# A change to a kernel

A Trainium2 kernel in raw Bass. Each change is traced through the code before it is run; then its result is given, and at the end why.

## The inputs

From the reference program:

~~~python
kernel_name = 'mk_adj_ffn_d1_adj_r2_1af256'
~~~

The reference program's inputs, by name, type and shape:

~~~text
x: float32 [8192, 128]
adj: float32 [8192, 8192]
L0_gnn_gcn_w: float32 [128, 128]
L0_gnn_gcn_b: float32 [128]
L0_gnn_ln_g: float32 [128]
L0_gnn_ln_b: float32 [128]
L0_gnn_w_in: float32 [128, 512]
L0_gnn_conv_w: float32 [256, 4]
L0_gnn_conv_b: float32 [256]
L0_gnn_w_xp: float32 [256, 40]
L0_gnn_w_dt: float32 [8, 256]
L0_gnn_b_dt: float32 [256]
L0_gnn_A_log: float32 [256, 16]
L0_gnn_D_skip: float32 [256]
L0_gnn_w_out: float32 [256, 128]
L0_ffn_W1: float32 [128, 512]
L0_ffn_b1: float32 [512]
L0_ffn_Wg: float32 [512, 8]
L0_ffn_bg: float32 [8]
L0_ffn_Wd: float32 [8, 512, 128]
L0_ffn_bd: float32 [8, 128]
~~~

## The kernel

This version passes the check below. Parts that the changes do not touch are left out, as marked.

~~~python
from contextlib import ExitStack
import concourse.bass as bass
from concourse import mybir
P = 128
T = 512
SLOTS = 16
GROUP = 2
RING = 4
BC_RING = 4
EPS = 1e-5
TAPS = 4
EXPERTS = 8
PICKS = 4
FLUSH = 5
REC = 2 * P + 2
OUT_SLOTS = (0, 10, 11, 12)
EVEN = (2,) * SLOTS
# ... lines 18 to 23 left out
LEAD = {0: (4, 3, 3, 3, 3, 3), 1: (4, 3, 2), 2: (3, 3), 3: (4,)}
FRONT = {0: (6, 6, 7, 7, 8, 8, 9, 10, 11, 12, 12, 13, 14, 15, 15, 15),
# ... lines 26 to 36 left out
EXP_LN_SET = "natural_log_exp_and_others"
COLS = {}
# ... lines 39 to 44 left out
def gnn_mamba_moe(nc, x_rows, x_cols, adj, vecs, consts, sel, gcn_w, w_in, w_xp, w_dt, w_out, W1, Wg, Wd, bd, out):
    J = x_rows.shape[1]
    N = x_cols.shape[1]
    TILES = N // T
    GROUPS = J // GROUP
    BLOCKS = T // P
    BATCHES = TILES - 4
    SPACE = EXPERTS * 2048
    AREAS, PARTS = 4, 8
    assert TILES % 2 == 0 and TILES >= 6 and GROUPS % RING == 0 and GROUP * GROUPS == J
    with ExitStack() as ctx:
# ... lines 56 to 69 left out
        negA = sb("negA", [P, 2, SLOTS])
# ... lines 71 to 84 left out
        rows_sb = sb("rows_sb", [2 * SLOTS, T])
        bc_ring = sb("bc_ring", [P, BC_RING, 2, T])
        bc_dram = nc.dram_tensor("bc_dram", (2, SLOTS, 2, T), F32)
# ... lines 88 to 90 left out
        state = sb("state", [P, 2, SLOTS])
# ... lines 92 to 128 left out
        absent = sb("absent", [P, FLUSH, PICKS])
        row_at = sb("row_at", [P, 2 + FLUSH, PICKS], U32)
        owner = sb("owner", [P, 2 + FLUSH, PICKS], U32)
        out_at = sb("out_at", [P, 2, PICKS], U32)
        got = sb("got", [P, 2, PICKS, REC])
# ... lines 134 to 138 left out
        def carve(first, n):
            return late_[:, first:first + n]
# ... lines 141 to 154 left out
        ps_e = bank("ps_e", 2)
        x_flat = x_rows.rearrange("p j c -> (p j) c")
        def vec(name, j=0, n=1):
            first = COLS[name][0] + j
            return vec_sb[:, first:first + n]
        def scratch(e, n):
            return (hidden, h_c)[e].rearrange("p a b n -> p (a b n)")[:, 0:n * P].rearrange("p (j d) -> p j d", d=P)
        def h_bank(k):
            return (ps_e[:, 0], ps_e[:, 1], ps_y[:, 0], ps_f[:, 1])[k]
        def lane_of(f):
            return ((front_a, H3, ps_f), (bt_sb, H2, ps_e))[f % 2]
        def rows_of(f):
            return (got[:, 0], got[:, 1], got_late[:, 0], got_late[:, 1], got[:, 0])[f]
# ... lines 168 to 206 left out
        bc_in = [sem(f"bc_in{k}", 16 * SLOTS // BC_RING) for k in range(BC_RING)]
# ... lines 208 to 210 left out
        decay_ready, inject_ready, scan_ready = (
            sem("decay_ready", SLOTS), sem("inject_ready", SLOTS), sem("scan_ready", SLOTS))
        hc_ready, state_ready, y_step = sem("hc_ready", SLOTS), sem("state_ready", SLOTS), sem("y_step", SLOTS)
        y_ready, wout_done, x_in, x1_ready = sem("y_ready"), sem("wout_done"), sem("x_in", 16), sem("x1_ready")
        stat_step = sem("stat_step", 2 * BLOCKS + 1)
        ln2_ready, rstd2_ready, xn_ready = sem("ln2_ready"), sem("rstd2_ready"), sem("xn_ready", BLOCKS)
        id_step = sem("id_step")
        xt_done, xt_ready = sem("xt_done"), sem("xt_ready")
        h_done, h_ready, logit_done = sem("h_done", 4), sem("h_ready", 4), sem("logit_done")
        gate_step, expo_ready, rank_done = sem("gate_step", 7), sem("expo_ready"), sem("rank_done")
        dest_step, scat_in = sem("dest_step", 5), sem("scat_in", 16 * BLOCKS)
        ctrl_step, flush_step = sem("ctrl_step", 10), sem("flush_step", 15)
        row_in, wd_in, out_in = ([sem(f"{n}{r}", 8 * PICKS) for r in range(2)] for n in ("row_in", "wd_in", "out_in"))
        bt_done, bt_ready = sem("bt_done"), sem("bt_ready")
        bh_done, bh_ready, by_done = sem("bh_done", 4), sem("bh_ready", 4), sem("by_done", PICKS)
        o_ready = sem("o_ready", PICKS + 1)
        row_late, wd_late_in = [sem(f"row_late{f}") for f in range(FLUSH)], [sem(f"wd_late{f}") for f in range(FLUSH)]
        dense_in, coef_ready, coef_t_done, coef_t_ready = (
            sem("dense_in"), sem("coef_ready"), sem("coef_t_done"), sem("coef_t_ready"))
        base_done, unit_done, sum_step, last_out = sem("base_done"), sem("unit_done"), sem("sum_step"), sem("last_out")
        class Count:
            def __init__(self, eng, i):
                self.eng, self.i = eng, i
            def value(self, s, d, n):
                v = (self.i + d) * PER[s.name] + n
                return v if v > 0 else None
            def landed(self, pair, d, r):
                self.wait(pair[r], d, 16 * PICKS - 8 * PICKS * r)
            def wait(self, s, d, n):
                v = self.value(s, d, n)
                if v is not None:
                    self.eng.wait_ge(s, v)
        def stages(i):
            live = lambda k: 0 <= k < TILES
            return dict(adjacency=live(i + 2), front=live(i + 1), mamba=live(i), ffn=live(i - 1), scatter=live(i - 2),
                        batch=0 <= i - 4 < BATCHES, late=0 <= i - 5 < BATCHES)
        def bodies(eng, body):
            for i in range(-2, TILES):
                body(i, i % 2, **stages(i))
        def groups_at(i, s):
            found, tile = [], i + 1
            for table in (LEAD, MAIN):
                counts = table.get(i, () if table is LEAD else SHARE)
                if 0 <= tile < TILES and counts:
                    first = GROUPS - sum(counts) if table is LEAD else 0
                    at = first + sum(counts[:s])
# ... lines 257 to 259 left out
        def next_state(s, mamba, front):
            if s + 1 < SLOTS:
                return ((0, s + 1),) if mamba else ()
# ... lines 263 to 265 left out
        def _(sp):
# ... lines 267 to 284 left out
            def load_rows(dst, slot, done):
                for j in range(PICKS):
                    first = sp.value_load(row_at[0:1, slot, j:j + 1], min_val=0, max_val=SPACE - EXPERTS * (P - 1) - 1)
                    sp.dma_start(dst[:, j], bins.ap()[bass.ds(first, P, EXPERTS)]).then_inc(done, 16)
# ... lines 289 to 293 left out
            def body(i, p, adjacency, front, mamba, ffn, scatter, batch, late):
                c = Count(sp, i)
                q = 1 - p
                if i == TILES - 2:
                    sp.wait_ge(adj_used, GROUPS * TILES)
                    sp.dma_start(wd_dense, Wd).then_inc(dense_in, 16)
                    sp.dma_start(bd_cells, bd[0:BLOCKS * EXPERTS].rearrange("p b c -> p (b c)")).then_inc(dense_in, 16)
                for s in range(SLOTS):
# ... lines 302 to 309 left out
                    if i in (1, 2, 3):
                        k = SLOTS * (i - 1) + s
                        for n in range(AREAS * PARTS * k // (3 * SLOTS), AREAS * PARTS * (k + 1) // (3 * SLOTS)):
# ... lines 313 to 320 left out
                    if s == 9 and batch:
                        for n in range(AREAS):
                            sp.wait_ge(zero_in[n], 16 * PARTS)
                        c.wait(ctrl_step, -4, 10)
                        c.wait(scat_in, -2, 16 * BLOCKS)
                        c.wait(o_ready, -6, PICKS + 1)
                        load_rows(got[:, p], p, row_in[p])
                    if s == 10 and batch:
                        sp.wait_ge(part_in, 16)
                        c.wait(by_done, -6, PICKS)
                        load_experts(wd_ring[:, p], p, wd_in[p])
                    if s == 13 and i == TILES - 1:
# ... lines 333 to 339 stand in the diff
                            dma.wait_op(x1_ready, used, "sem-ge")
                        dma.then_inc(x_in, 16)
            def late_rows(f):
                sp.wait_ge(flush_step, 15 * f + 15)
                load_rows(rows_of(f), 2 + f, row_late[f])
            def late_experts(f, d):
                if d is not None:
# ... lines 347 to 355 stand in the diff
            sp.wait_ge(o_ready, (BATCHES + 1) * (PICKS + 1))
            late_rows(4)
            late_experts(4, -3)
            sp.wait_ge(sum_step, 1 + 9 * BLOCKS)
            sp.dma_start(out[(TILES - 1) * T:, :].rearrange("(b p) c -> p b c", p=P), sums).then_inc(last_out, 16)
            for r in range(2):
                sp.wait_ge(out_in[r], 16 * PICKS * ((BATCHES + FLUSH + 1 - r) // 2))
            sp.wait_ge(last_out, 16)
        @block.gpsimd
        def _(pool):
# ... lines 366 to 375 left out
            def scatter_rows(q, b):
                nc.gpsimd.indirect_dma_start(
                    out=bins.ap(), out_offset=bass.IndirectOffsetOnAxis(ap=dest[:, b:b + 1], axis=0),
                    in_=rec[:, q, b], in_offset=None).then_inc(scat_in, 16)
            def scatter_out(r, j):
                nc.gpsimd.indirect_dma_start(
                    out=out, out_offset=bass.IndirectOffsetOnAxis(ap=out_at[:, r, j:j + 1], axis=0),
                    in_=o_sb[:, r, j], in_offset=None, bounds_check=N - 1, oob_is_err=False).then_inc(out_in[r], 16)
            def body(i, p, adjacency, front, mamba, ffn, scatter, batch, late):
# ... lines 385 to 392 stand in the diff
                            pool.wait_ge(zero_in[i - 2], 16 * PARTS)
# ... lines 394 to 403 stand in the diff
                            c.wait(inject_ready, d, t + 1)
                        c.wait(y_step, 0, s - 1)
# ... lines 406 to 426 stand in the diff
            part = J // 8
            for e in range(8):
                rows = slice(e * part, (e + 1) * part)
                act.dma_start(nodes[:, rows], x_rows[:, rows]).then_inc(node_in[e], 16)
            act.preload_act_table_set(EXP_LN_SET)
# ... lines 432 to 451 left out
            def logit_columns(c, front):
                c.wait(part_logits, -1, 1)
                if front:
                    c.wait(hn_ready, 1, 1)
                nc.scalar.activation(front_b[:], ps_y[:, 0], ACT.Identity, bias=bg_col[:, 0:1]).then_inc(cols_ready, 1)
            def body(i, p, adjacency, front, mamba, ffn, scatter, batch, late):
                c = Count(act, i)
                q = 1 - p
                fast = ffn and not front
                f = FRONT.get(i, range(SLOTS))
                def keep_state(s):
                    for d, t, live in ((0, s - 1, mamba), (-1, SLOTS - 1, ffn)):
# ... lines 464 to 466 left out
                def exp_decay(s):
                    for d, t in next_state(s, mamba, front):
# ... lines 469 to 474 left out
                def fetch_rows(s):
                    for d, t in ((0, s + 2), (1, s + 2 - SLOTS)):
                        if (mamba if d == 0 else front) and 0 <= t < SLOTS:
# ... lines 478 to 481 left out
                                          bc_dram.ap()[p if d == 0 else q, t:t + 1].broadcast_to([P, 2, T])
                                          ).then_inc(bc_in[t % BC_RING], 16)
# ... lines 484 to 490 stand in the diff
                        c.wait(adj_used, 1, GROUPS)
                        c.wait(xz_done, 1, 0)
# ... lines 493 to 506 left out
                    if ffn and s == (2 if fast else 4):
                        c.wait(stat_step, -1, 2 * BLOCKS)
                        nc.scalar.activation(rstd2[:], moments[:, :, 1], ACT.Ln, bias=eps_col[:, 0:1]
# ... lines 510 to 521 stand in the diff
                        c.wait(conv_step, 1, 0)
                        nc.scalar.copy(conv_in[:, :, 0:TAPS - 1], conv_in[:, :, T:T + TAPS - 1]
# ... lines 524 to 536 left out
                    if front and s == f[7]:
                        c.wait(y_ready, -1, 1)
                        for h in range(2):
# ... lines 540 to 546 stand in the diff
                        c.wait(conv_step, 1, 2 * (TAPS - 1))
# ... lines 548 to 559 stand in the diff
                        c.wait(rows_out, 1, 0)
                        nc.scalar.copy(rows_sb[:], ps_f[96:128, 0]).then_inc(rows_ready, 1)
                        c.wait(dt_done, 1, 0)
# ... lines 563 to 569 stand in the diff
                    if front and s == f[11]:
                        c.wait(wout_done, 0, 0)
                        if ffn:
                            c.wait(h_done, -1, 4)
# ... lines 574 to 579 left out
                    if front and s == f[12]:
                        for h in range(2):
                            c.wait(abs_ready, 1, h + 1)
                            nc.scalar.activation(soft[:, h], soft[:, h], ACT.Exp, scale=-1.0).then_inc(exp_ready, 1)
# ... lines 584 to 605 stand in the diff
                c.wait(bt_done, 0, 1)
                c.wait(bh_done, -2, 4)
                nc.scalar.copy(cols[:], bank[:, 0]).then_inc(bt_ready, 1)
            def gelu(f, ks):
                c = Count(act, BATCHES + f)
                _, hid, bank = lane_of(f)
                c.wait(by_done, -2, PICKS)
                for k in ks:
# ... lines 614 to 623 stand in the diff
            nc.scalar.activation(rstd2[:], rstd2[:], ACT.Exp, scale=-0.5).then_inc(rstd2_ready, 1)
            c.wait(stat_step, -1, 2 * BLOCKS + 1)
            for b in range(BLOCKS):
                nc.scalar.activation(xn_rows[:, 1, b], x1_rows[:, 1, b], ACT.Identity,
                                     bias=shift[:, b:b + 1], scale=rstd2[:, b:b + 1]).then_inc(xn_ready, 1)
            c.wait(xt_done, -1, 1)
            nc.scalar.copy(xn_cols, ps_y[:, 0]).then_inc(xt_ready, 1)
# ... lines 631 to 647 stand in the diff
                gelu(f, (2, 3))
        @block.vector
        def _(dve):
# ... lines 651 to 696 left out
            def control(c, d, r, flush):
                mark = flush_step if flush else ctrl_step
                def after(n):
                    if flush:
                        dve.wait_ge(flush_step, 15 * d + n)
                    else:
                        c.wait(ctrl_step, d, n)
# ... lines 704 to 738 left out
            def finish(c, d, r, rows, bank, f=None):
                c.landed(out_in, d - 2, r)
                if f is None:
                    nc.vector.tensor_copy(out_at[:, r], rows[:, :, REC - 1]).then_inc(o_ready, 1)
                else:
                    nc.vector.tensor_tensor(out_at[:, r], rows[:, :, REC - 1], absent[:, f], ALU.max
                                            ).then_inc(o_ready, 1)
                c.wait(by_done, d, PICKS)
                for j in range(PICKS):
# ... lines 748 to 753 stand in the diff
                counts = ps_y[:, 0, 0:BLOCKS * EXPERTS].rearrange("p (b e) -> p b e", b=BLOCKS)
                nc.vector.tensor_tensor(place[:], counts, over_blocks(tail[:]), ALU.add).then_inc(dest_step, 1)
                c.wait(dest_step, d, 1)
                nc.vector.tensor_tensor(place[:], place[:], pick_bf[:], ALU.mult).then_inc(dest_step, 1)
                c.wait(dest_step, d, 2)
                with nc.allow_low_precision(reason="one whole number and zeros are added"):
                    nc.vector.reduce_sum(dest[:], place[:], AX).then_inc(dest_step, 1)
                c.wait(dest_step, d, 3)
                nc.vector.tensor_scalar(dest[:], dest[:], SPACE - 1, None, ALU.bitwise_and
                                        ).then_inc(dest_step, 1)
                nc.vector.tensor_tensor(tail[:], ps_y[:, 0, BLOCKS * EXPERTS:(BLOCKS + 1) * EXPERTS], tail[:],
                                        ALU.add).then_inc(dest_step, 1)
            def residual(c, q):
                c.wait(wout_done, -1, 1)
                c.wait(x_in, -1, 16)
                c.wait(scat_in, -3, 16 * BLOCKS)
                nc.vector.tensor_tensor(x1_rows[:, q], ps_y[:, 0].rearrange("p (b c) -> p b c", b=BLOCKS),
                                        x_tile[:], ALU.add).then_inc(x1_ready, 1)
                c.wait(x1_ready, -1, 1)
                for b in range(BLOCKS):
                    nc.vector.bn_stats(stats[:, b], x1_rows[:, q, b]).then_inc(stat_step, 1)
                c.wait(stat_step, -1, BLOCKS)
                nc.vector.tensor_scalar_add(id_col[:, q], id_col[:, q], float(2 * T)).then_inc(id_step, 1)
                for b in range(BLOCKS):
                    nc.vector.bn_aggr(moments[:, b], stats[:, b]).then_inc(stat_step, 1)
            def norm_shift(c):
                c.wait(rstd2_ready, -1, 1)
                c.wait(xn_ready, -2, BLOCKS)
                nc.vector.scalar_tensor_tensor(out=shift[:], in0=moments[:, :, 0], scalar=-1.0, in1=rstd2[:],
                                               op0=ALU.mult, op1=ALU.mult).then_inc(stat_step, 1)
            def gated(c, q):
                t = SLOTS - 1
# ... lines 786 to 788 left out
                c.wait(y_step, -1, SLOTS)
                nc.vector.tensor_tensor(y_gated[:], y_sum[:], z_sb[:, q], ALU.mult).then_inc(y_ready, 1)
            def logits_below_max(c):
                c.wait(logit_done, -1, 1)
                c.wait(gate_step, -1, 0)
                sums_of = ps_y[:, 0, 0:BLOCKS * EXPERTS].rearrange("p (b e) -> p b e", b=BLOCKS)
                nc.vector.reduce_max(top[:, 0], sums_of, AX).then_inc(gate_step, 1)
                c.wait(gate_step, -1, 1)
                nc.vector.tensor_tensor(logit[:], sums_of, over_experts(top[:, 0]), ALU.subtract
                                        ).then_inc(gate_step, 1)
            def probability(c, q):
                c.wait(gate_step, -1, 2)
                nc.vector.scalar_tensor_tensor(out=pick[:], in0=logit[:], scalar=0.0,
                                               in1=over_blocks(vec("desc", 0, EXPERTS)), op0=ALU.is_ge,
                                               op1=ALU.mult).then_inc(gate_step, 1)
                c.wait(expo_ready, -1, 1)
                nc.vector.reduce_sum(top[:, 2], expo[:], AX).then_inc(gate_step, 1)
                c.wait(gate_step, -1, 3)
                nc.vector.reduce_max(top[:, 1], pick[:], AX).then_inc(gate_step, 1)
                c.wait(gate_step, -1, 4)
                nc.vector.reciprocal(prob_col[:, q], top[:, 2]).then_inc(gate_step, 1)
                c.wait(gate_step, -1, 5)
                c.wait(rank_done, -2, 1)
                nc.vector.tensor_tensor(pick_bf[:], over_blocks(vec("desc", 0, EXPERTS)),
                                        over_experts(top[:, 1]), ALU.is_equal).then_inc(gate_step, 1)
            def body(i, p, adjacency, front, mamba, ffn, scatter, batch, late):
                c = Count(dve, i)
                q = 1 - p
                fast = ffn and not front
                f = FRONT.get(i, range(SLOTS))
                for s in range(SLOTS):
                    if mamba:
# ... lines 821 to 827 left out
                                                                ALU.mult, ALU.add)
# ... lines 829 to 847 stand in the diff
                        nc.vector.tensor_tensor(front_a[:], ps_f[:, 0], front_b[:], ALU.mult).then_inc(hn_ready, 1)
# ... lines 849 to 852 left out
                    if ffn and s == 0:
                        gated(c, q)
                    if mamba and s == 1:
# ... lines 856 to 863 left out
                    if mamba and s > 1:
# ... lines 865 to 867 left out
                    if front and s == f[7]:
                        for k in range(1, TAPS):
                            for h in range(2):
# ... lines 871 to 873 left out
                                    c.wait(conv_step, 1, 2 * (k - 2) + h + 1)
# ... lines 875 to 885 stand in the diff
                        c.wait(inject_ready, 0, SLOTS)
# ... lines 887 to 890 left out
                    for d, t in next_state(s, mamba, front):
                        c.wait(dtu_ready, d, 1)
                        c.wait(bc_in[t % BC_RING], d, 16 * (t // BC_RING + 1))
                        c.wait(scan_ready, d, t)
# ... lines 895 to 906 stand in the diff
                for n in range(4):
                    e = 4 * half + n
                    at = 1 + 9 * b + e
                    dve.wait_ge(sum_step, max(at - 1, 1))
                    src, w = dense_bank(u % 3)[:, n * P:(n + 1) * P], coef[:, b, e:e + 1]
                    if e == 1:
                        step = nc.vector.tensor_scalar_mul(odd_sum, src, w)
                    else:
                        acc = odd_sum if e % 2 else sums[:, b]
                        step = nc.vector.scalar_tensor_tensor(out=acc, in0=src, scalar=w, in1=acc,
                                                              op0=ALU.mult, op1=ALU.add)
                    step.then_inc(sum_step, 1)
                if half:
                    dve.wait_ge(sum_step, 1 + 9 * b + 8)
# ... lines 921 to 952 stand in the diff
                for n, (stationary, moving) in enumerate(pairs):
# ... lines 954 to 960 left out
            def transpose(rows, bank):
                for j in range(PICKS):
                    last = nc.tensor.transpose(bank[:, j * P:(j + 1) * P], rows[:, j, 0:P], ident)
                last.then_inc(bt_done, 1)
# ... lines 965 to 969 left out
            def rank():
                flat = cells(pick_bf[:])
                n = BLOCKS * EXPERTS
                nc.tensor.matmul(ps_y[:, 0, 0:n], tri[:], flat, start=True, stop=False)
                for b in range(1, BLOCKS):
                    nc.tensor.matmul(ps_y[:, 0, b * EXPERTS:n], ones[:], flat[:, 0:n - b * EXPERTS],
                                     start=False, stop=(b == BLOCKS - 1))
                product(ps_y[:, 0, n:n + EXPERTS], [(ones[:], pick_bf[:, b]) for b in range(BLOCKS)]
                        ).then_inc(rank_done, 1)
# ... lines 979 to 996 left out
            def logit_parts_of(c):
                c.wait(h_ready, -1, 4)
                logit_parts()
            def body(i, p, adjacency, front, mamba, ffn, scatter, batch, late):
                c = Count(pe, i)
                q = 1 - p
                fast = ffn and not front
                f = FRONT.get(i, range(SLOTS))
                for s in range(SLOTS):
# ... lines 1006 to 1029 left out
                        product(ps_f[:, 1], [(mean, front_a[:])]).then_inc(var_done, 1)
                    if ffn and s == 2:
# ... lines 1032 to 1038 stand in the diff
                        c.wait(hn_ready, 1, 1)
                        for k in range(2):
                            product(ps_f[:, k], [(win_sb[:, k], front_a[:])]).then_inc(xz_done, 1)
                    if front and s == f[6]:
# ... lines 1043 to 1049 stand in the diff
                        for k in range(4):
                            if k == 3:
                                c.wait(xz_ready, 1 if front else 0, 4 if front else 0)
                            product(h_bank(k), [(w1_sb[:, k], xn_cols)]).then_inc(h_done, 1)
# ... lines 1054 to 1057 left out
                    if front and s == f[9]:
                        c.wait(low_ready, 1, 1)
                        if ffn:
                            c.wait(h_ready, -1, 1)
                        c.wait(rows_ready, 1, 1)
# ... lines 1063 to 1098 stand in the diff
                c.wait(bh_ready, -2, 4)
                c.wait(o_ready, -2, PICKS + 1)
                transpose(rows_of(f), lane_of(f)[2][:, 0])
            def hidden_units(f, ks):
                c = Count(pe, BATCHES + f)
                cols, _, bank = lane_of(f)
                c.wait(bt_ready, 0, 1)
                for k in ks:
                    if k > 1:
                        c.wait(bh_ready, 0, k - 1)
                    product(bank[:, 1 - k % 2], [(w1_sb[:, k], cols[:])]).then_inc(bh_done, 1)
            def expert(f):
                Count(pe, BATCHES + f).wait(bh_ready, 0, 4)
                pe.wait_ge(wd_late_in[f], 16 * PICKS)
                experts(lane_of(f)[1], experts_of(f), lane_of(f)[2][:, 1])
            def unit(u):
                b, half = u // 2, u % 2
                if u >= 3:
                    v = u - 3
                    pe.wait_ge(sum_step, 1 + 9 * (v // 2) + 4 * (v % 2) + 4)
# ... lines 1119 to 1169 stand in the diff
    import concourse.bacc as bacc
    from concourse.bass_utils import run_bass_kernel_spmd
    a = {k.replace("L0_", ""): np.asarray(v) for k, v in inputs.items()}
    x, adj = a["x"], a["adj"]
    N, D = x.shape
# ... lines 1175 to 1178 left out
    for name, v in (("gcn_b", a["gnn_gcn_b"][:, None]), ("ln_g", a["gnn_ln_g"][:, None]),
# ... lines 1180 to 1185 left out
        first, n = COLS[name]
        vecs[:, first:first + n] = v
# ... lines 1188 to 1195 left out
    for first in (0, 32, 64):
        w_xp[:, :, first:first + 8] = xp[:, :, 0:8]
        w_dt[first:first + 8] = a["gnn_w_dt"].reshape(8, 2, P)
# ... lines 1199 to 1219 left out
~~~

## The check

Each version is built for the chip and then run in the instruction-level simulator with its race detector on. The run must end, and the outputs must be finite and agree with the reference within bounds. A version can fail by a data race, a semaphore race, a deadlock, NaN or inf, wrong values, a read of memory that it has not written, or a refusal by the build. The simulator fills memory that was never written with NaN and refuses most reads of bytes that still belong to an earlier tile. The race detector takes semaphore waits and drains, with what follows from them, as order. Queue order serves between TensorE's matmuls and transposes, except in the row-tile case below; on another engine it does not order a compute instruction's write after an earlier compute instruction's read, whatever the distance. It also counts as data races, when nothing orders them, two engines on one PSUM bank and 32-partition quadrant, reads included; two matmuls from different row tiles of one tiling mode into one bank and quadrant; and two Pool instructions in which different Q7 cores both read or both write the same 16 partitions, the cores being counted from each operand's start partition. A wait on an engine's compute instruction covers its earlier compute instructions. Most reads of SBUF or PSUM bytes last written under another tensor's name are refused, padding included.

## Change 1, to the kernel above

~~~diff
--- before.py
+++ after.py
@@ -333,7 +333,11 @@
                         c.wait(scat_in, -1, 16 * BLOCKS)
                         late_rows(0)
                         late_experts(0, -2)
-                    if s == SLOTS - 1 and mamba:
+                    if s == 14 and i == TILES - 1:
+                        c.wait(o_ready, -4, PICKS + 1)
+                        late_rows(1)
+                        late_experts(1, -2)
+                    if s == (8 if ffn and not front else SLOTS - 1) and mamba:
                         used = c.value(x1_ready, 0, 0)
                         dma = sp.dma_start(x_tile[:], x_flat[i * T:(i + 1) * T, :].rearrange("(b p) c -> p b c", p=P))
                         if used is not None:
@@ -347,9 +351,7 @@
                     Count(sp, BATCHES + f).wait(by_done, d, PICKS)
                 load_experts(experts_of(f), 2 + f, wd_late_in[f])
             bodies(sp, body)
-            late_rows(1)
             late_rows(2)
-            late_experts(1, -2)
             late_experts(2, None)
             late_rows(3)
             late_experts(3, -3)
@@ -385,8 +387,9 @@
                 c = Count(pool, i)
                 q = 1 - p
                 fast = ffn and not front
+                out_slots = (0, 2, 3, 4) if fast else OUT_SLOTS
                 for s in range(SLOTS):
-                    if late and s in OUT_SLOTS:
+                    if late and s in out_slots:
                         c.wait(o_ready, -5, PICKS + 1)
                     if scatter and s == 1:
                         if i - 2 < AREAS:
@@ -394,10 +397,6 @@
                         c.wait(dest_step, -2, 5)
                         c.wait(xn_ready, -2, BLOCKS)
                         c.wait(id_step, -2, 1)
-                    if fast and s == 10:
-                        c.wait(dest_step, -1, 5)
-                        c.wait(xn_ready, -1, BLOCKS)
-                        c.wait(id_step, -1, 1)
                     if mamba:
                         c.wait(scan_ready, 0, s + 1)
                         for d, t in next_state(s, mamba, front):
@@ -406,21 +405,29 @@
                         nc.gpsimd.tensor_tensor(h_c[:, s % 2], hidden[:, s % 2],
                                                 over_halves(bc_ring[:, s % BC_RING, 1]), ALU.mult
                                                 ).then_inc(hc_ready, 1)
-                    if late and s in OUT_SLOTS:
-                        scatter_out(q, OUT_SLOTS.index(s))
-                    if scatter and s in (1, 2, 3, 4):
-                        b = s - 1
-                        scatter_rows(p, b)
-                    if fast and s in (10, 11):
-                        for b in (2 * s - 20, 2 * s - 19):
+                    if late and s in out_slots:
+                        scatter_out(q, out_slots.index(s))
+                    if scatter and s in ((1,) if fast else (1, 2, 3, 4)):
+                        for b in range(BLOCKS) if fast else (s - 1,):
+                            scatter_rows(p, b)
+                    if fast and s == 6:
+                        c.wait(dest_step, -1, 5)
+                        c.wait(xn_ready, -1, BLOCKS)
+                        c.wait(id_step, -1, 1)
+                    if fast and s in (6, 7):
+                        for b in (2 * s - 12, 2 * s - 11):
                             scatter_rows(q, b)
+                    if fast and s in (11, 12):
+                        c.wait(o_ready, -4, PICKS + 1)
+                        for j in (2 * s - 22, 2 * s - 21):
+                            scatter_out(p, j)
             bodies(pool, body)
             def store_rows(f):
                 k = BATCHES + f
                 Count(pool, k).wait(o_ready, 0, PICKS + 1)
                 for j in range(PICKS):
                     scatter_out(k % 2, j)
-            for f in range(-1, FLUSH):
+            for f in range(FLUSH):
                 store_rows(f)
         @block.scalar
         def _(act):
@@ -484,7 +491,7 @@
                 for s in range(SLOTS):
                     keep_state(s)
                     fetch_rows(s)
-                    ahead = i in FRONT and s < SLOTS - 1
+                    ahead = (i in FRONT or fast) and s < SLOTS - 1
                     if ahead:
                         exp_decay(s)
                     if front and s == f[0]:
@@ -510,12 +517,12 @@
                                              ).then_inc(ln2_ready, 1)
                         c.wait(ln2_ready, -1, 1)
                         nc.scalar.activation(rstd2[:], rstd2[:], ACT.Exp, scale=-0.5).then_inc(rstd2_ready, 1)
-                    if ffn and s == (3 if fast else 5):
+                    if ffn and s == (2 if fast else 5):
                         c.wait(stat_step, -1, 2 * BLOCKS + 1)
                         for b in range(BLOCKS):
                             nc.scalar.activation(xn_rows[:, q, b], x1_rows[:, q, b], ACT.Identity,
                                                  bias=shift[:, b:b + 1], scale=rstd2[:, b:b + 1]).then_inc(xn_ready, 1)
-                    if ffn and s == (4 if fast else 6):
+                    if ffn and s == (3 if fast else 6):
                         c.wait(xt_done, -1, 1)
                         nc.scalar.copy(xn_cols, ps_y[:, 0]).then_inc(xt_ready, 1)
                     if front and s == f[6]:
@@ -540,7 +547,7 @@
                             c.wait(xz_done, 1, h + 3)
                             nc.scalar.activation(z_sb[:, q, h], ps_f[:, h], ACT.Identity,
                                                  bias=xz_bias[:, h + 2:h + 3]).then_inc(xz_ready, 1)
-                    middle = not ahead and (s in (8, 11, 13) or fast and s == 5)
+                    middle = not ahead and (s in (8, 11, 13))
                     if middle:
                         exp_decay(s)
                     if front and s == f[8]:
@@ -548,12 +555,12 @@
                         nc.scalar.activation(u_sb[:], u_sb[:], ACT.Silu).then_inc(u_ready, 1)
                         c.wait(xz_ready, 1, 4)
                         nc.scalar.activation(z_sb[:, q], z_sb[:, q], ACT.Silu)
-                    if ffn and s == (5 if fast else 8):
-                        c.wait(h_done, -1, 4)
-                        for k in (3, 0, 1, 2):
+                    if ffn and s == (4 if fast else 8):
+                        for k in range(4) if fast else (3, 0, 1, 2):
+                            c.wait(h_done, -1, k + 1 if fast else 4)
                             nc.scalar.activation(H[:, k], h_bank(k), ACT.Gelu, bias=vec("b1", k)
                                                  ).then_inc(h_ready, 1)
-                    if front and s == f[8] or ffn and s == (5 if fast else 8):
+                    if front and s == f[8] or ffn and s == (4 if fast else 8):
                         act.preload_act_table_set(EXP_LN_SET)
                     if front and s == f[9]:
                         c.wait(dbc_done, 1, 1)
@@ -563,7 +570,9 @@
                         nc.scalar.copy(low_sb[:], ps_f[0:40, 0]).then_inc(low_ready, 1)
                         c.wait(rows_ready, 1, 1)
                         act.dma_start(bc_dram.ap()[q].rearrange("s h n -> h s n"), rows_sb[:]).then_inc(rows_out, 16)
-                    if batch and s == 10:
+                    if ffn and fast and s == 5:
+                        logit_columns(c, front)
+                    if batch and s == (5 if fast else 10):
                         c.wait(bt_done, -4, 1)
                         c.wait(bh_done, -5, 4)
                         nc.scalar.copy(bt_sb[:], ps_e[:, 0]).then_inc(bt_ready, 1)
@@ -584,22 +593,35 @@
                         for h in range(2):
                             c.wait(exp_ready, 1, h + 1)
                             nc.scalar.activation(soft[:, h], soft[:, h], ACT.Ln, bias=1.0).then_inc(soft_ready, 1)
-                    if ffn and s == (7 if fast else 13):
+                    if ffn and s == (6 if fast else 13):
                         c.wait(gate_step, -1, 2)
                         nc.scalar.activation(expo[:], logit[:], ACT.Exp).then_inc(expo_ready, 1)
-                    if batch and s in (11, 13):
-                        if s == 11:
+                    if batch and s in ((6, 7) if fast else (11, 13)):
+                        if s == (6 if fast else 11):
                             c.wait(by_done, -5, PICKS)
-                        for k in (s - 11, s - 10):
+                        for k in (0, 1) if s in (6, 11) else (2, 3):
                             c.wait(bh_done, -4, k + 1)
                             nc.scalar.activation(H2[:, k], ps_e[:, 1 - k % 2], ACT.Gelu, bias=vec("b1", k)
                                                  ).then_inc(bh_ready, 1)
                         act.preload_act_table_set(EXP_LN_SET)
                     if not ahead and not middle:
                         exp_decay(s)
-                    if ffn and s == (6 if fast else 10):
+                    if ffn and not fast and s == 10:
                         logit_columns(c, front)
-            bodies(act, body)
+                    if fast and s == 10:
+                        columns(0)
+                    if fast and s == 11:
+                        gelu(0, (0, 1))
+                        act.preload_act_table_set(EXP_LN_SET)
+                    if fast and s == 12:
+                        columns(1)
+                        gelu(0, (2, 3))
+                        act.preload_act_table_set(EXP_LN_SET)
+                    if fast and s == 13:
+                        gelu(1, (0, 1))
+                        act.preload_act_table_set(EXP_LN_SET)
+                    if fast and s == 15:
+                        gelu(1, (2, 3))
             def columns(f):
                 c = Count(act, BATCHES + f)
                 cols, _, bank = lane_of(f)
@@ -614,10 +636,8 @@
                     c.wait(bh_done, 0, k + 1)
                     nc.scalar.activation(hid[:, k], bank[:, 1 - k % 2], ACT.Gelu, bias=vec("b1", k)
                                          ).then_inc(bh_ready, 1)
+            bodies(act, body)
             c = Count(act, TILES)
-            columns(0)
-            gelu(0, (0, 1))
-            gelu(0, (2, 3))
             c.wait(stat_step, -1, 2 * BLOCKS)
             nc.scalar.activation(rstd2[:], moments[:, :, 1], ACT.Ln, bias=eps_col[:, 0:1]).then_inc(ln2_ready, 1)
             c.wait(ln2_ready, -1, 1)
@@ -631,17 +651,14 @@
             for k in range(4):
                 c.wait(h_done, -1, k + 1)
                 nc.scalar.activation(H[:, k], dense_bank(k), ACT.Gelu, bias=vec("b1", k)).then_inc(h_ready, 1)
-            columns(1)
-            gelu(1, (0, 1))
+            columns(2)
+            gelu(2, (0, 1))
             logit_columns(c, False)
-            gelu(1, (2, 3))
+            gelu(2, (2, 3))
             c.wait(gate_step, -1, 2)
             nc.scalar.activation(expo[:], logit[:], ACT.Exp).then_inc(expo_ready, 1)
-            columns(2)
-            gelu(2, (0, 1))
             act.wait_ge(coef_t_done, 1)
             nc.scalar.copy(coef_t[:], ps_y[0:BLOCKS * EXPERTS, 0, 0:P]).then_inc(coef_t_ready, 1)
-            gelu(2, (2, 3))
             for f in (3, 4):
                 columns(f)
                 gelu(f, (0, 1))
@@ -748,6 +765,12 @@
                     nc.vector.scalar_tensor_tensor(out=o_sb[:, r, j], in0=bank[:, j * P:(j + 1) * P],
                                                    scalar=rows[:, j, 2 * P:2 * P + 1], in1=rows[:, j, P:2 * P],
                                                    op0=ALU.mult, op1=ALU.add).then_inc(o_ready, 1)
+            def choose(f):
+                dve.wait_ge(flush_step, 15 * f)
+                control(None, f, 2 + f, True)
+            def finish_late(f):
+                dve.wait_ge(row_late[f], 16 * PICKS)
+                finish(Count(dve, BATCHES + f), 0, (BATCHES + f) % 2, rows_of(f), lane_of(f)[2][:, 1], f)
             def destinations(c, d):
                 c.wait(rank_done, d, 1)
                 c.wait(scat_in, d - 1, 16 * BLOCKS)
@@ -829,19 +852,19 @@
                         scan.then_inc(scan_ready, 1)
                     if scatter and s == 0:
                         destinations(c, -2)
-                    if fast and s == 9:
-                        destinations(c, -1)
-                        c.wait(ctrl_step, -4, 10)
-                        control(c, 0, 2, True)
+                    if fast and s == 1:
+                        residual(c, q)
+                    if fast and s == 6:
+                        probability(c, q)
                     if batch and s == 1:
                         c.wait(dest_step, -2, 5)
                         c.wait(ctrl_step, -5, 10)
                         c.landed(row_in, -6, p)
                         c.landed(wd_in, -6, p)
                         control(c, -4, p, False)
-                    if ffn and s == (1 if fast else 3):
+                    if ffn and not fast and s == 3:
                         residual(c, q)
-                    if ffn and s == (3 if fast else 4):
+                    if ffn and not fast and s == 4:
                         norm_shift(c)
                     if front and s == f[4]:
                         c.wait(rstd_ready, 1, 1)
@@ -875,11 +898,21 @@
                                 nc.vector.scalar_tensor_tensor(
                                     out=u_sb[:, h], in0=conv_in[:, h, k:k + T], scalar=vec("conv_w", TAPS * h + k),
                                     in1=u_sb[:, h], op0=ALU.mult, op1=ALU.add).then_inc(conv_step, 1)
-                    if ffn and s == (7 if fast else 12):
+                    if fast and s == 1:
+                        norm_shift(c)
+                    if ffn and s == (5 if fast else 12):
                         logits_below_max(c)
-                    if ffn and s == (8 if fast else 14):
+                    if ffn and not fast and s == 14:
                         probability(c, q)
-                    if batch and s == 15:
+                    if fast and s == 6:
+                        destinations(c, -1)
+                        c.wait(ctrl_step, -4, 10)
+                        choose(0)
+                    if fast and s == 8:
+                        choose(1)
+                    if fast and s == 14:
+                        finish_late(0)
+                    if batch and s == (10 if fast else 15):
                         c.landed(row_in, -4, p)
                         finish(c, -4, p, got[:, p], ps_e[:, 1])
                     if front and s == f[15]:
@@ -895,12 +928,6 @@
                         nc.vector.tensor_tensor(inject[:], dtu_sb[:], over_halves(bc_ring[:, t % BC_RING, 0]),
                                                 ALU.mult).then_inc(inject_ready, 1)
             bodies(dve, body)
-            def choose(f):
-                dve.wait_ge(flush_step, 15 * f)
-                control(None, f, 2 + f, True)
-            def finish_late(f):
-                dve.wait_ge(row_late[f], 16 * PICKS)
-                finish(Count(dve, BATCHES + f), 0, (BATCHES + f) % 2, rows_of(f), lane_of(f)[2][:, 1], f)
             def combine(u):
                 b, half = u // 2, u % 2
                 dve.wait_ge(unit_done, u + 1)
@@ -921,32 +948,27 @@
                     nc.vector.tensor_tensor(sums[:, b], sums[:, b], odd_sum, ALU.add).then_inc(sum_step, 1)
             c = Count(dve, TILES)
             gated(c, 1)
-            choose(1)
+            choose(2)
             residual(c, 1)
             norm_shift(c)
-            choose(2)
-            finish_late(0)
+            finish_late(1)
             choose(3)
             choose(4)
             logits_below_max(c)
             probability(c, 1)
             c.wait(gate_step, -1, 7)
             nc.vector.tensor_tensor(coef[:], pick_bf[:], over_experts(prob_col[:, 1]), ALU.mult).then_inc(coef_ready, 1)
-            finish_late(1)
+            finish_late(2)
             dve.wait_ge(base_done, 1)
             nc.vector.tensor_tensor(sums, ps_y[:, 0].rearrange("p (b c) -> p b c", b=BLOCKS), x1_rows[:, 1], ALU.add
                                     ).then_inc(sum_step, 1)
-            combine(0)
-            combine(1)
-            finish_late(2)
-            combine(2)
-            combine(3)
-            combine(4)
+            for u in range(5):
+                combine(u)
+            finish_late(3)
             combine(5)
-            finish_late(3)
             combine(6)
+            finish_late(4)
             combine(7)
-            finish_late(4)
         @block.tensor
         def _(pe):
             def product(dst, pairs):
@@ -1032,7 +1054,7 @@
                         c.wait(y_ready, -1, 1)
                         c.wait(dest_step, -1, 0)
                         residual_product()
-                    if ffn and s == 5:
+                    if ffn and s == (3 if fast else 5):
                         c.wait(xn_ready, -1, BLOCKS)
                         token_columns(q)
                     if front and s == f[5]:
@@ -1043,7 +1065,7 @@
                         for k in range(2):
                             c.wait(xz_ready, 1, k + 1)
                             product(ps_f[:, k], [(win_sb[:, 2 + k], front_a[:])]).then_inc(xz_done, 1)
-                    if ffn and s == 7:
+                    if ffn and s == (4 if fast else 7):
                         c.wait(xt_ready, -1, 1)
                         c.wait(bh_ready, -5, 4)
                         c.wait(o_ready, -5, PICKS + 1)
@@ -1063,36 +1085,45 @@
                         for h in range(2):
                             product(ps_f[:, 1 - h], [(wdt_sb[32 * h:32 * h + 8, h], low_sb[32 * h:32 * h + 8])]
                                     ).then_inc(dt_done, 1)
-                    if fast and s == 9:
-                        c.wait(gate_step, -1, 7)
-                        rank()
-                    if batch and s == 9:
-                        c.landed(row_in, -4, p)
-                        c.wait(h_ready, -1, 4)
-                        transpose(got[:, p], ps_e[:, 0])
-                    if ffn and s == (8 if fast else 11):
+                    if ffn and s == (5 if fast else 11):
                         if fast:
                             logit_parts_of(c)
                         c.wait(cols_ready, -1, 1)
                         logits()
+                    if batch and s == (5 if fast else 9):
+                        c.landed(row_in, -4, p)
+                        c.wait(h_ready, -1, 4)
+                        transpose(got[:, p], ps_e[:, 0])
                     if ffn and s == 10 and not fast:
                         logit_parts_of(c)
-                    if batch and s in (10, 12):
-                        if s == 10:
+                    if batch and s in ((6, 7) if fast else (10, 12)):
+                        first = s in (6, 10)
+                        if first:
                             c.wait(bt_ready, -4, 1)
                             c.wait(o_ready, -5, PICKS + 1)
-                        for k in (s - 10, s - 9):
-                            if s == 12:
+                        for k in (0, 1) if first else (2, 3):
+                            if not first:
                                 c.wait(bh_ready, -4, k - 1)
                             product(ps_e[:, 1 - k % 2], [(w1_sb[:, k], bt_sb[:])]).then_inc(bh_done, 1)
-                    if batch and s == 14:
+                    if fast and s == 6:
+                        c.wait(gate_step, -1, 7)
+                        rank()
+                    if batch and s == (8 if fast else 14):
                         c.wait(bh_ready, -4, 4)
                         c.landed(wd_in, -4, p)
                         experts(H2, wd_ring[:, p], ps_e[:, 1])
+                    if fast and s == 9:
+                        columns(0)
+                        hidden_units(0, (0, 1))
+                        hidden_units(0, (2, 3))
+                    if fast and s == 12:
+                        columns(1)
+                        expert(0)
+                        hidden_units(1, (0, 1))
+                        hidden_units(1, (2, 3))
                     if ffn and not fast and s == 15:
                         c.wait(gate_step, -1, 7)
                         rank()
-            bodies(pe, body)
             def columns(f):
                 c = Count(pe, BATCHES + f)
                 pe.wait_ge(row_late[f], 16 * PICKS)
@@ -1119,51 +1150,45 @@
                 product(dense_bank(u % 3), [(H[:, k, b * P:(b + 1) * P],
                                              wd_dense[:, k, 4 * half:4 * half + 4].rearrange("p e c -> p (e c)"))
                                             for k in range(4)]).then_inc(unit_done, 1)
+            bodies(pe, body)
             c = Count(pe, TILES)
-            columns(0)
-            hidden_units(0, (0, 1))
             c.wait(y_ready, -1, 1)
             c.wait(dest_step, -2, 5)
             residual_product()
-            hidden_units(0, (2, 3))
-            expert(0)
+            expert(1)
             c.wait(xn_ready, -1, BLOCKS)
             token_columns(1)
             c.wait(xt_ready, -1, 1)
             for k in range(4):
                 product(dense_bank(k), [(w1_sb[:, k], xn_cols)]).then_inc(h_done, 1)
-            columns(1)
-            hidden_units(1, (0, 1))
+            columns(2)
+            hidden_units(2, (0, 1))
             logit_parts_of(c)
+            hidden_units(2, (2, 3))
             c.wait(cols_ready, -1, 1)
             logits()
-            hidden_units(1, (2, 3))
-            expert(1)
-            columns(2)
-            hidden_units(2, (0, 1))
+            pe.wait_ge(dense_in, 32)
+            unit(0)
+            expert(2)
             pe.wait_ge(coef_ready, 1)
             nc.tensor.transpose(ps_y[0:BLOCKS * EXPERTS, 0, 0:P], cells(coef[:]), ident).then_inc(coef_t_done, 1)
-            hidden_units(2, (2, 3))
+            unit(1)
+            columns(3)
             pe.wait_ge(coef_t_ready, 1)
-            pe.wait_ge(dense_in, 32)
             product(ps_y[:, 0], [(coef_t[:], bd_cells)]).then_inc(base_done, 1)
-            unit(0)
-            unit(1)
-            expert(2)
             unit(2)
+            hidden_units(3, (0, 1))
             unit(3)
-            columns(3)
-            hidden_units(3, (0, 1))
+            hidden_units(3, (2, 3))
             unit(4)
-            hidden_units(3, (2, 3))
-            unit(5)
             expert(3)
             columns(4)
             hidden_units(4, (0, 1))
+            unit(5)
+            hidden_units(4, (2, 3))
             unit(6)
-            hidden_units(4, (2, 3))
+            expert(4)
             unit(7)
-            expert(4)
 def kernel(**inputs):
     import ml_dtypes
     import numpy as np
~~~

### Trace

1. Hunks in order.
- SP: f=1 loads (got[:,1], wd_late_in[1]) move to s=14 of the last tile; the x_tile load moves to s=8 there.
- Pool: late output scatters move to s=0,2,3,4; the four tile i-2 bin scatters merge at s=1; tile i-1 bin scatters move to 6,7; batch BATCHES-1 is stored at 11,12, so store_rows starts at f=0.
- Act: `ahead` also holds when fast; rstd2/xn, H gelu, logit_columns, batch gelu come earlier; columns/gelu of f=0,1 enter the body.
- DVE: residual and norm_shift at s=1, logits 5, probability, destinations and choose(0) at 6, choose(1) 8, batch finish 10, finish_late(0) 14; tail reordered.
- PE: the matching moves, f=0 at s=9 and f=1 at s=12, expert(0) at 12; tail reordered (ps_y, ps_e, ps_f, dense_bank).

2. `fast = ffn and not front` needs i+1 = TILES, so only i=TILES-1, where p=1, q=0. Batch index is i-4=BATCHES-1, late is BATCHES-2, and f=0 is batch BATCHES. Names: `bodies(act, body)` and `bodies(pe, body)` now follow the definitions of columns, gelu, expert and unit; choose and finish_late are defined above the DVE body. No name is unbound. choose(0) emits `wait_ge(flush_step, 0)`, met at once; the raw example also waits at 0.

3. Head of the tile, a cycle? DVE s=0: destinations(-2), gated. PE s=2 needs y_ready and dest_step, both from there. DVE s=1: scan(1), residual (wout_done from PE s=2), batch control, norm_shift, which needs rstd2_ready from Act s=2. Act s=2 first runs keep_state(2), needing scan(1), which is before norm_shift, then fetch_rows(2) for t=4, whose ring place was slot 0; Pool's slot 0 needs inject of slot 1, made at the end of DVE s=0. Then exp_decay(2) prepares slot 3. If it had to wait for scan(2), that scan stands behind norm_shift and the tile would lock; if decay has two places it needs scan(1) only. Lines 469 to 474 and the decay allocation are left out, so this stays open and unresolved, not a finding.

4. Act s=2 xn waits stat_step 2*BLOCKS+1 from norm_shift; PE s=3 waits xn_ready; Act s=3 copies ps_y; PE s=4 waits xt_ready before h_bank(2)=ps_y[:,0]. Gelu k waits h_done k+1, and banks ps_e0, ps_e1, ps_y0, ps_f1 differ. Writing ps_f1 while Act reads ps_e0 shares no bank. Closed.

5. s=5: PE logit_parts after h_ready 4, Act logit_columns after part_logits, PE logits after cols_ready, DVE after logit_done. Then PE transposes got[:,1] to ps_e[:,0]; h_ready 4 frees it. Act order is logit_columns, then bt copy, the same as PE's. SP's row load needs ctrl_step -4 (DVE s=1) and scat_in -2 (Pool s=1): neither depends on s=5. No cycle.

6. s=6: Act emits expo (gate_step 2) before the batch gelu. PE emits k=0,1, then rank behind gate_step 7; probability adds five to the two. DVE probability needs expo_ready only, then destinations need rank_done. PE k=0 needs bt_ready from Act s=5. No cycle. ps_y is overwritten by rank only after DVE's reads (gate_step 7). PE s=7 k=2,3 wait bh_ready 1,2 from Act s=6.

7. scat_in: could tile i-1 increments satisfy a wait for tile i-2? destinations(-1) waits `scat_in, d - 1, 16 * BLOCKS`, and Pool's s=6 scatters wait dest_step -1 5. The second set starts after the first landed. The merged four at s=1 sit below waits for dest_step, xn_ready and id_step. Closed.

8. SP reuse. late_rows(0) writes got[:,0], last used by batch BATCHES-2, finished by DVE a tile earlier; flush_step 15 covers that finish, and its by_done covers PE's transpose. late_rows(1) writes got[:,1] behind `c.wait(o_ready, -4, PICKS + 1)` from DVE s=10 and flush_step 30 from s=8. late_experts(1,-2) waits by_done of BATCHES-1. Bins are complete through scat_in -1 at s=13. x_tile at s=8 waits x1_ready >= i, the residual of DVE s=1, which needs no SP step later than it.

9. f=0 on PE s=9: row_late[0] comes from SP s=13, whose needs are met by DVE s=6 and Pool s=6,7. columns(0) writes ps_f[:,0]; PE has waited on Act's h_ready and DVE's gate_step in this tile, so earlier readers are past. hidden_units(0,(2,3)) waits gelu k=0,1 at Act s=11. PE columns(1) at s=12 precedes expert(0); Act s=12 likewise takes columns(1) before gelu(0,(2,3)). columns(1) needs o_ready of BATCHES-1 (DVE s=10) and bh_ready 4 (Act s=7). The ps_e reuse is covered by these.

10. DVE s=14 finish_late(0) waits by_done of f=0: PE s=12 needs Act s=12, whose keep_state needs scan(11). Act s=13 and s=15 need scans up to 14, and scan(14) precedes finish_late(0). Its `landed(out_in, -2, 0)` asks for batch BATCHES-2, stored by Pool at s=0,2,3,4. Pool s=11,12 stores batch BATCHES-1 from side p=1. o_ready, bh_ready, bt_ready keep batch order. No cycle.

11. H3 is written at Act s=11 while mamba still runs. Its allocation is left out, so an alias cannot be tested; no printed line shows one.

12. Tail PSUM: PE now runs columns(2), into ps_f[:,0], right after the H products in dense_bank(0..3), without h_ready. dense_bank is left out. ps_e plus ps_f take four banks and ps_y at least one of the eight, so at most three remain for 0..2, and index 3 must share or be another. ps_y[:,0] fits: xt_ready frees it and h_ready protects it before logit_parts. Nothing printed puts it in ps_f[:,0]. Open but not shown.

13. Tail progress: finish_late(1) needs expert(1), after residual_product. unit(0), expert(2), coef transpose: DVE makes coef before finish_late(2), and expert(2) needs only Act's f=2 gelus. unit(3) waits sum_step 5, combine(0), which follows base_done issued before unit(2). finish_late(3) follows combine(4), and PE has unit(4) then expert(3). unit(5) waits combine(2). expert(4) precedes unit(7), as finish_late(4) precedes combine(7). No cycle.

14. choose(2) now precedes the tail residual, so SP may load f=2 earlier. flush_step 45 still follows gated, hence all scans and Pool products. If experts_of(2) were in hidden, Act's keep_state(15) read would no longer be covered; experts_of is left out, so this stays a doubt. rows_of(2) is got_late.

15. Weighing: every printed wait chain closes. The riskiest new access is late_rows(1) into got[:,1], closed by `c.wait(o_ready, -4, PICKS + 1)`. What remains lies in left-out allocations: decay depth (a lock), dense_bank(3), H3 and experts_of(2) (races). None is shown to fail, so a pass is forecast.

Verdict before the run: it passes the check (chance of passing: 67 in 100).

### Result

The version passed the check. It also gave the right result on a Trainium2 chip.

## Why change 1 passed

A near version failed with a data race:

~~~text
RaceCondition: Single-core race (core 0)
WRITE(got) without proper synchronization with prior op READ(got) which is DVE instruction #1779, but this WRITE is only synchronized with DVE instructions through #1770. The current op is SDMA packets on HWDGE queue of SP (qSPDynamicHW) engines 0,1,2,3,4,5,6,7,8,9,10,11,12,13,14,15 (#693 on engine 0).
Prior Instruction I-12617 : DVE TensorCopy wait:S[out_in1]>=320 out=[dt.uint32@out_at_set+4:[[8, 128], [1, 4]]] in=[dt.float32@got_set+1289:[[2064, 128], [258, 4]]]  update:S[o_ready]++1
[cut]
~~~

From that version to this one:

~~~diff
--- before.py
+++ after.py
@@ -335,5 +335,5 @@
                         late_experts(0, -2)
                     if s == 14 and i == TILES - 1:
-                        c.wait(o_ready, -5, PICKS + 1)
+                        c.wait(o_ready, -4, PICKS + 1)
                         late_rows(1)
                         late_experts(1, -2)
~~~

The easiest place to break was the early load for f=1. `rows_of(1)` is `got[:, 1]`, the buffer that the last batch uses in tile `TILES - 1`, where p=1.

Before the change, `late_rows(1)` waited for `flush_step` 30 from a `choose(1)` issued after the body, so behind the batch's `finish`. Now `choose(1)` runs at s=8 and `finish(c, -4, p, got[:, p], ps_e[:, 1])` at s=10, so `flush_step` 30 no longer covers that read. What covers it is `c.wait(o_ready, -4, PICKS + 1)`: five increments per batch, the last after all reads of the rows. `finish` also waits for `by_done`, so PE's transpose is behind it.

The near version waited with -5, one batch short. Its message names the pair: the SP write of `got` against a DVE TensorCopy reading `got_set+1289`. That is 4·258 + 257, the last field of the first record of `got[:, 1]`; the step of 258 takes the same field of the other three. Its wait `out_in1` >= 320 gives (i-6)·32+32, so i=15 and batch 11, the last of 12. Order reached only DVE #1770, likely in `choose(1)`, and the read is #1779. The deciding rule, that only semaphore waits and drains, with what follows from them, order a DMA write after another engine's read, comes from the check and the message. The chip gave the right result.

The trace in hindsight. The forecast was right. Step 8 decided it, with the right line and both sources, `o_ready` at s=10 and `flush_step` 30 at s=8.
False: step 1, "rstd2/xn, H gelu, logit_columns, batch gelu come earlier": rstd2 stays at s=2 when fast; xn moves from 3 to 2. Step 6, "DVE probability needs expo_ready only": it also has `gate_step` waits and `c.wait(rank_done, -2, 1)`, met by an earlier tile. Step 13, "expert(2) needs only Act's f=2 gelus": it also waits `wd_late_in[2]`.
Steps 3, 11, 12 and 14 left doubts on left-out lines (decay depth, H3, `dense_bank(3)`, `experts_of`). The pass shows no lock or reported race there in this run; the allocations remain unprinted.

To carry over. When a load into a reused buffer moves ahead and the step whose semaphore it relied on moves before the buffer's last reader, check that a remaining wait counts up to that reader's own batch, not the one before.
